# A change to a kernel

A Trainium2 kernel in Tile for eight cores. Each change is traced through the code before it is run; then its result is given, and at the end why.

## The inputs

From the reference program:

~~~python
kernel_name = 'mk_sandwich_d1_jaxref_r4_3895c6'
_drawn_inputs = setup_float32
def setup_float32(seed: int=0):
    np.random.seed(seed)
    _w = jnp.asarray
    def _L0_attn_setup():
        import jax, jax.numpy as jnp
        import numpy as np
        import math
        B, S, D = (4, 512, 256)
        H = 16
        HD = D // H
        DL = 64
        LAMBDA_DECAY = 0.01
        key = jax.random.key(0)
        ks = jax.random.split(key, 8)
        sc = lambda fan_in: 1.0 / math.sqrt(fan_in)
        return {'x': jax.random.normal(ks[0], (B, S, D), dtype=jnp.float32), 'W_q': jax.random.normal(ks[1], (D, D), dtype=jnp.float32) * sc(D), 'W_k': jax.random.normal(ks[2], (D, D), dtype=jnp.float32) * sc(D), 'W_v': jax.random.normal(ks[3], (D, D), dtype=jnp.float32) * sc(D), 'W_o': jax.random.normal(ks[4], (D, D), dtype=jnp.float32) * sc(D), 'W_down_kv': jax.random.normal(ks[5], (D, DL), dtype=jnp.float32) * sc(D), 'W_up_k': jax.random.normal(ks[6], (DL, D), dtype=jnp.float32) * sc(DL), 'W_up_v': jax.random.normal(ks[7], (DL, D), dtype=jnp.float32) * sc(DL)}
    _L0_attn_in = _L0_attn_setup()
    def _L0_ffn_setup():
        import jax, jax.numpy as jnp
        import numpy as np
        HIDDEN = 256
        N_ROUTED = 16
        N_SHARED = 2
        TOP_K = 2
        MID_R = HIDDEN // 4
        MID_S = HIDDEN // 2
        key = jax.random.key(0)
        ks = jax.random.split(key, 8)
        s = 0.02
        return {'x': jax.random.normal(ks[0], (2, 256, HIDDEN), dtype=jnp.float32), 'router_w': jax.random.normal(ks[1], (HIDDEN, N_ROUTED), dtype=jnp.float32) * s, 'wg_r': jax.random.normal(ks[2], (N_ROUTED, HIDDEN, MID_R), dtype=jnp.float32) * s, 'wu_r': jax.random.normal(ks[3], (N_ROUTED, HIDDEN, MID_R), dtype=jnp.float32) * s, 'wd_r': jax.random.normal(ks[4], (N_ROUTED, MID_R, HIDDEN), dtype=jnp.float32) * s, 'wg_s': jax.random.normal(ks[5], (N_SHARED, HIDDEN, MID_S), dtype=jnp.float32) * s, 'wu_s': jax.random.normal(ks[6], (N_SHARED, HIDDEN, MID_S), dtype=jnp.float32) * s, 'wd_s': jax.random.normal(ks[7], (N_SHARED, MID_S, HIDDEN), dtype=jnp.float32) * s}
    _L0_ffn_in = _L0_ffn_setup()
    _d = {'L0_attn_x': _L0_attn_in['x'], 'L0_attn_W_q': _L0_attn_in['W_q'], 'L0_attn_W_k': _L0_attn_in['W_k'], 'L0_attn_W_v': _L0_attn_in['W_v'], 'L0_attn_W_o': _L0_attn_in['W_o'], 'L0_attn_W_down_kv': _L0_attn_in['W_down_kv'], 'L0_attn_W_up_k': _L0_attn_in['W_up_k'], 'L0_attn_W_up_v': _L0_attn_in['W_up_v'], 'L0_ffn_router_w': _L0_ffn_in['router_w'], 'L0_ffn_wg_r': _L0_ffn_in['wg_r'], 'L0_ffn_wu_r': _L0_ffn_in['wu_r'], 'L0_ffn_wd_r': _L0_ffn_in['wd_r'], 'L0_ffn_wg_s': _L0_ffn_in['wg_s'], 'L0_ffn_wu_s': _L0_ffn_in['wu_s'], 'L0_ffn_wd_s': _L0_ffn_in['wd_s']}
    _x0 = _d['L0_attn_x']
    _d['L0_attn_x'] = jax.random.normal(jax.random.fold_in(jax.random.key(0), 1), (2, 2048, 256), dtype=_x0.dtype)
    del _x0
    return _d
def setup_float32(seed=0):
    import zlib
    import numpy as np
    out = dict(_drawn_inputs(seed))
    spreads = {}
    factors = {}
    for name, (base, spread) in spreads.items():
        noise = np.random.default_rng([zlib.crc32(name.encode()), seed]).standard_normal(out[name].shape)
        drawn = base * np.exp(spread * noise) if base else spread * noise
        out[name] = jnp.asarray(drawn.astype(out[name].dtype))
    for name, factor in factors.items():
        out[name] = (out[name] * factor).astype(out[name].dtype)
    return out
def setup_inputs():
    return {k: jnp.asarray(v).astype(jnp.bfloat16) for k, v in setup_float32(0).items()}
~~~

## The kernel

This version passes the check below.

~~~python
import math
from contextlib import ExitStack
import ml_dtypes
import numpy as np
import concourse.bass as bass
from concourse import mybir
F32 = mybir.dt.float32
BF = mybir.dt.bfloat16
U32 = mybir.dt.uint32
ALU = mybir.AluOpType
ACTF = mybir.ActivationFunctionType
AX = mybir.AxisListType
LAM = 0.01
EPS = 1e-5
def input_shard_spec():
    return {"L0_attn_x": ("core_a", None, None)}
def _tables():
    t = np.zeros((4, 128, 12), np.float32)
    lq = math.log(1.0 / 16.0)
    for c in range(4):
        for p in range(128):
            before = p % 32 < 16
            row = [-LAM, lq] if before else [LAM, -LAM * 511 + lq]
            row += [LAM, -LAM * 511] if before else [-LAM, 0.0]
            row += [math.exp(LAM * 511) if before else 0.0, 0.0 if before else math.exp(LAM * 511)]
            for r in (1, 2, 3):
                if c + r < 4:
                    row.append(0.0 if before else math.exp(-LAM * (512 * r - 511)))
                else:
                    row.append(math.exp(-LAM * (512 * (4 - r) - 511)) if before else 0.0)
            t[c, p, : len(row)] = row
    return t
def kernel(tc, ins, outs):
    nc = tc.nc
    np_bf = ml_dtypes.bfloat16
    x = ins["L0_attn_x"]
    out = outs[0]
    tab_d = nc.inline_tensor(_tables(), name="facs")
    ident_d = nc.inline_tensor(np.eye(128).astype(np_bf), name="ident_bf")
    identf_d = nc.inline_tensor(np.eye(128).astype(np.float32), name="ident_f32")
    jj, ii = np.meshgrid(np.arange(128), np.arange(128), indexing="ij")
    dm_d = nc.inline_tensor(np.exp(-2 * LAM * np.maximum(jj - ii, 0)).astype(np.float32), name="dmat")
    sel = np.zeros((16, 8, 128), np.float32)
    for m in range(8):
        sel[2 * m, m, :64] = 1
        sel[2 * m + 1, m, 64:] = 1
    sel_d = nc.inline_tensor(sel.reshape(16, 1024).astype(np_bf), name="selmat")
    with ExitStack() as es:
        wp = es.enter_context(tc.sbuf_pool(name="wp", bufs=1))
        sb = es.enter_context(tc.sbuf_pool(name="sb", bufs=2))
        pp = es.enter_context(tc.sbuf_pool(name="pp", bufs=4))
        pa = es.enter_context(tc.psum_pool(name="pa", bufs=1))
        def W(shape, dt, name):
            return wp.tile(shape, dt, name=name)
        xs = [W([128, 4, 256], BF, f"x{r}") for r in range(4)]
        pid = nc.sync.partition_id()
        def load_x(r):
            nc.sync.dma_start(
                out=xs[r][:],
                in_=x[0, bass.ds(((pid + r) % 4) * 512, 512), :].rearrange("(a p) d -> p a d", p=128),
            )
        wk = W([128, 2, 256], BF, "wk")
        wv = W([128, 2, 256], BF, "wv")
        wq = W([128, 2, 256], BF, "wq")
        wd = W([128, 2, 64], BF, "wd")
        wuk = W([64, 256], BF, "wuk")
        wuv = W([64, 256], BF, "wuv")
        ident = W([128, 128], BF, "ident")
        identf = W([128, 128], F32, "identf")
        tab = W([128, 12], F32, "tab")
        dm = W([128, 1, 128], F32, "dm")
        load_x(0)
        nc.scalar.dma_start(out=wk[:], in_=ins["L0_attn_W_k"][:, :].rearrange("(k p) d -> p k d", p=128))
        nc.scalar.dma_start(out=wv[:], in_=ins["L0_attn_W_v"][:, :].rearrange("(k p) d -> p k d", p=128))
        nc.scalar.dma_start(out=ident[:], in_=ident_d[:, :])
        nc.sync.dma_start(
            out=tab[:], in_=tab_d[bass.ds(pid % 4, 1), :, :].rearrange("a p f -> p (a f)")
        )
        nc.scalar.dma_start(out=wd[:], in_=ins["L0_attn_W_down_kv"][:, :].rearrange("(k p) d -> p k d", p=128))
        nc.scalar.dma_start(out=wq[:], in_=ins["L0_attn_W_q"][:, :].rearrange("(k p) d -> p k d", p=128))
        nc.sync.dma_start(out=wuk[:], in_=ins["L0_attn_W_up_k"][:, :])
        nc.sync.dma_start(out=wuv[:], in_=ins["L0_attn_W_up_v"][:, :])
        load_x(1)
        nc.sync.dma_start(out=dm[:, 0, :], in_=dm_d[:, :])
        load_x(2)
        load_x(3)
        wo = W([128, 2, 256], BF, "wo")
        rw = W([128, 2, 16], BF, "rw")
        wg = W([128, 2, 1280], BF, "wg")
        wu = W([128, 2, 1280], BF, "wu")
        wdn = W([128, 10, 256], BF, "wdn")
        selt = W([16, 1024], BF, "selt")
        nc.sync.dma_start(out=identf[:], in_=identf_d[:, :])
        nc.sync.dma_start(out=wo[:], in_=ins["L0_attn_W_o"][:, :].rearrange("(k p) n -> p k n", p=128))
        nc.sync.dma_start(out=rw[:], in_=ins["L0_ffn_router_w"][:, :].rearrange("(k p) e -> p k e", p=128))
        for dst, r_, s_ in ((wg, "L0_ffn_wg_r", "L0_ffn_wg_s"), (wu, "L0_ffn_wu_r", "L0_ffn_wu_s")):
            for k in range(2):
                nc.sync.dma_start(
                    out=dst[:, k, 0:1024].rearrange("p (e m) -> p e m", m=64),
                    in_=ins[r_][:, k * 128 : (k + 1) * 128, :].rearrange("e p m -> p e m"),
                )
                nc.sync.dma_start(
                    out=dst[:, k, 1024:1280].rearrange("p (e m) -> p e m", m=128),
                    in_=ins[s_][:, k * 128 : (k + 1) * 128, :].rearrange("e p m -> p e m"),
                )
        nc.sync.dma_start(
            out=wdn[:, 0:8, :],
            in_=ins["L0_ffn_wd_r"][:, :, :].rearrange("e m d -> (e m) d").rearrange("(t p) d -> p t d", p=128),
        )
        nc.sync.dma_start(out=wdn[:, 8:10, :], in_=ins["L0_ffn_wd_s"][:, :, :].rearrange("n p d -> p n d"))
        nc.sync.dma_start(out=selt[:], in_=sel_d[:, :])
        es.enter_context(
            tc.manual_schedule(
                engines={
                    mybir.EngineType.PE,
                    mybir.EngineType.Activation,
                    mybir.EngineType.DVE,
                    mybir.EngineType.Pool,
                }
            )
        )
        mhalf = W([128, 4], F32, "mhalf")
        nc.vector.memset(mhalf[:], -0.5)
        warm = W([128, 4], F32, "warm")
        io512 = W([128, 512], F32, "io512")
        nc.gpsimd.iota(io512[:], pattern=[[1, 512]], base=0, channel_multiplier=0, allow_small_or_imprecise_dtypes=True)
        io16 = io512[:, 0:16]
        facq = W([128, 512], F32, "facq")
        fack = W([128, 512], F32, "fack")
        vs = W([128, 16, 16, 32], BF, "vs")
        qs = W([128, 4, 512], BF, "qs")
        kp = W([128, 4, 512], BF, "kp")
        km = W([128, 4, 512], BF, "km")
        ko = W([128, 4, 3, 512], BF, "ko")
        def banks(pool):
            def get(dt=F32):
                return pool.tile([128, 512 if dt == F32 else 1024], dt, name="w", tag="w")[:]
            return get
        def dup(ap):
            p = ap.shape[0]
            n = ap.shape[1] // 16
            return ap.rearrange("p (h d) -> p h d", d=16).unsqueeze(2).to_broadcast([p, n, 2, 16])
        def stats(blocks, name):
            n = len(blocks)
            st = sb.tile([128, n, 6], F32, name=name + "st", tag=f"st{n}", bufs=4)
            mv = sb.tile([128, n, 2], F32, name=name + "mv", tag=f"mv{n}", bufs=8)
            for i in range(n):
                nc.vector.bn_stats(st[:, i, :], blocks[i])
            for i in range(n):
                nc.vector.bn_aggr(mv[:, i, :], st[:, i, :])
            ve = sb.tile([128, n], F32, name=name + "ve", tag=f"ve{n}", bufs=4)
            nc.vector.tensor_scalar(ve[:], mv[:, :, 1], EPS, None, op0=ALU.add)
            rs = sb.tile([128, n], F32, name=name + "rs", tag=f"rs{n}", bufs=8)
            nc.gpsimd.tensor_tensor(rs[:], ve[:], mhalf[:, 0:n], op=ALU.pow)
            return mv, rs
        xns = [W([128, 4, 256], BF, f"xn{r}") for r in range(4)]
        xnT = [W([128, 2, 512], BF, f"xnT{r}") for r in range(4)]
        xst = {}
        def x_stats(r, half):
            xst[r, half] = stats([xs[r][:, 2 * half + i, :] for i in range(2)], "x")
        def x_norm(r, a, eng):
            mv, rs = xst[r, a // 2]
            i = a % 2
            eng.tensor_scalar(
                xns[r][:, a, :], xs[r][:, a, :], mv[:, i, 0:1], rs[:, i : i + 1], op0=ALU.subtract, op1=ALU.mult
            )
        def x_trans(r, half, bk, copy):
            p = bk(BF)
            for k in range(2):
                for i in range(2):
                    a = 2 * half + i
                    nc.tensor.transpose(
                        p[:, k * 256 + i * 128 : k * 256 + i * 128 + 128], xns[r][:, a, k * 128 : (k + 1) * 128], ident[:]
                    )
            copy(
                xnT[r][:, :, half * 256 : half * 256 + 256],
                p[:, 0:512].rearrange("p (k n) -> p k n", k=2),
            )
        wck = W([128, 2, 512], BF, "wck")
        wcv = W([128, 2, 256], BF, "wcv")
        wqd = W([128, 2, 512], BF, "wqd")
        def proj(p, w, r, g, c0, c1):
            for k in range(2):
                nc.tensor.matmul(
                    p[:, 0 : c1 - c0],
                    lhsT=w[:, k, g * 128 : (g + 1) * 128],
                    rhs=xnT[r][:, k, c0:c1],
                    start=k == 0,
                    stop=k == 1,
                )
        def k_out(dst, p, c0, c1, col):
            nc.vector.scalar_tensor_tensor(
                dst, p, tab[:, col : col + 1], fack[:, c0:c1], op0=ALU.mult, op1=ALU.mult
            )
        def prep_k0(g, bk):
            p = bk()
            proj(p, wck, 0, g, 0, 512)
            k_out(kp[:, g, 0:128], p[:, 0:128], 0, 128, 4)
            k_out(km[:, g, 128:512], p[:, 128:512], 128, 512, 5)
        def prep_k0_rest(g, bk):
            p = bk()
            proj(p, wck, 0, g, 128, 512)
            k_out(kp[:, g, 128:512], p[:, 0:384], 128, 512, 4)
        def prep_k(r, g, bk):
            p = bk()
            proj(p, wck, r, g, 0, 512)
            k_out(ko[:, g, r - 1, :], p, 0, 512, 5 + r)
        def prep_q(g, c0, c1, bk):
            p = bk()
            proj(p, wqd, 0, g, c0, c1)
            nc.vector.tensor_tensor(qs[:, g, c0:c1], p[:, 0 : c1 - c0], facq[:, c0:c1], op=ALU.mult)
        def prep_v(r, a2, bk, copy):
            p = bk()
            for a in (2 * a2, 2 * a2 + 1):
                for k in range(2):
                    nc.tensor.matmul(
                        p[:, (a % 2) * 256 : (a % 2) * 256 + 256],
                        lhsT=xnT[r][:, k, a * 128 : (a + 1) * 128],
                        rhs=wcv[:, k, :],
                        start=k == 0,
                        stop=k == 1,
                    )
            copy(
                vs[:, 4 * r + 2 * a2 : 4 * r + 2 * a2 + 2, :, 0:16],
                p.rearrange("p (a h d) -> p a h d", a=2, d=16),
            )
        order = []
        for a in range(4):
            if a < 3:
                order += [(a, g, r, h) for r in range(4) for g in range(4) for h in range(4)]
            else:
                order += [(a, g, r, h) for g in range(4) for r in range(4) for h in range(4)]
        tiles = []
        while order:
            n = 3 - len(tiles) % 2
            tiles.append(order[:n])
            order = order[n:]
        accs = {}
        def qk(ps, t, ti):
            n = 3 - ti % 2
            s = ps.tile([128, n, 512], F32, name="s", tag=f"s{n}")
            pt = pp.tile([128, n, 512], BF, name="p", tag=f"p{n}")
            for kk in range(4):
                for i, (a, g, r, h) in enumerate(t):
                    rows = slice(32 * h, 32 * h + 32)
                    cols = slice(kk * 128, kk * 128 + 128)
                    if r == 0:
                        kt = (kp if kk <= a else km)[rows, g, cols]
                    else:
                        kt = ko[rows, g, r - 1, cols]
                    nc.tensor.matmul(
                        s[:, i, cols], lhsT=kt, rhs=qs[rows, g, a * 128 : (a + 1) * 128], start=True, stop=True
                    )
            own = [i for i, (a, g, r, h) in enumerate(t) if r == 0]
            while own:
                n = sum(1 for i in own if t[i][0] == t[own[0]][0])
                a, i = t[own[0]][0], own[0]
                v = s[:, i : i + n, a * 128 : (a + 1) * 128]
                nc.vector.tensor_tensor(v, v, dm[:].to_broadcast([128, n, 128]), op=ALU.mult)
                own = own[n:]
            nc.scalar.activation(pt[:, 0 : len(t), :], s[:, 0 : len(t), :], ACTF.Exp)
            return pt
        def pv(t, pt):
            done = []
            for kk in range(4):
                for i, (a, g, r, h) in t:
                    if a not in accs:
                        accs[a] = pa.tile([128, 512], F32, name="acc", tag="acc")
                    nc.tensor.matmul(
                        accs[a][32 * h : 32 * h + 32, g * 128 : (g + 1) * 128],
                        lhsT=vs[:, 4 * r + kk, 4 * g + h, :],
                        rhs=pt[:, i, kk * 128 : (kk + 1) * 128],
                        start=(g, r, kk) == (0, 0, 0),
                        stop=(r, kk) == (3, 3),
                        skip_group_check=True,
                    )
            for _, (a, g, r, h) in t:
                if (r, h) == (3, 3):
                    if a == 3:
                        done.append((a, [g]))
                    elif g == 3:
                        done.append((a, [0, 1, 2, 3]))
            return done
        osb = {}
        def norm(a, gs, bk):
            if a not in osb:
                osb[a] = W([128, 256], BF, f"o_{a}")
            g0, n = gs[0], len(gs)
            u = sb.tile([128, 512], F32, name="u", tag="u")
            nc.vector.tensor_copy(u[:, 0 : n * 128], accs[a][:, g0 * 128 : (g0 + n) * 128])
            yield
            p = bk()
            for i in range(n):
                nc.tensor.transpose(p[:, i * 128 : (i + 1) * 128], u[:, i * 128 : (i + 1) * 128], identf[:])
            v = p[:, 0 : n * 128].rearrange("p (h d) -> p h d", d=32)
            rc = sb.tile([128, 16], F32, name="rc", tag="rc")
            nc.vector.reciprocal(rc[:, 0 : 4 * n], v[:, :, 16])
            nc.vector.tensor_tensor(
                osb[a][:, g0 * 64 : (g0 + n) * 64].rearrange("p (h d) -> p h d", d=16),
                v[:, :, 0:16],
                rc[:, 0 : 4 * n].unsqueeze(2).to_broadcast([128, 4 * n, 16]),
                op=ALU.mult,
            )
            yield
        def post(a, bk, tail):
            def T(shape, dt, name):
                return W(shape, dt, f"{name}_{a}")
            p = bk(BF)
            for k in range(2):
                nc.tensor.transpose(p[:, k * 128 : (k + 1) * 128], osb[a][:, k * 128 : (k + 1) * 128], ident[:])
            oT = T([128, 2, 128], BF, "oT")
            nc.vector.tensor_copy(oT[:].rearrange("p k n -> p (k n)"), p[:, 0:256])
            yield
            y = bk()[:, 0:256]
            for k in range(2):
                nc.tensor.matmul(y, lhsT=oT[:, k, :], rhs=wo[:, k, :], start=k == 0, stop=k == 1)
            mv1, rs1 = stats([y], "y")
            yield
            x1s = T([128, 256], F32, "x1s")
            nc.vector.scalar_tensor_tensor(x1s[:], y, rs1[:, 0:1], xs[0][:, a, :], op0=ALU.mult, op1=ALU.add)
            mv, rs = stats([x1s[:]], "z")
            yield
            x2 = T([128, 256], BF, "x2")
            nc.vector.tensor_scalar(x2[:], x1s[:], mv[:, 0, 0:1], rs[:, 0:1], op0=ALU.subtract, op1=ALU.mult)
            nb = T([128, 1], F32, "nb")
            nc.vector.tensor_tensor(nb[:], mv1[:, 0, 0:1], rs1[:, 0:1], op=ALU.mult)
            yield
            p = bk(BF)
            for k in range(2):
                nc.tensor.transpose(p[:, k * 128 : (k + 1) * 128], x2[:, k * 128 : (k + 1) * 128], ident[:])
            x2T = T([128, 2, 128], BF, "x2T")
            nc.vector.tensor_copy(x2T[:].rearrange("p k n -> p (k n)"), p[:, 0:256])
            yield
            def mid(w, m, cnt):
                p = bk()
                for i in range(cnt):
                    for k in range(2):
                        nc.tensor.matmul(
                            p[:, i * 128 : (i + 1) * 128],
                            lhsT=w[:, k, (m + i) * 128 : (m + i + 1) * 128],
                            rhs=x2T[:, k, :],
                            start=k == 0,
                            stop=k == 1,
                        )
                return p[:, 0 : cnt * 128]
            def gate(m, cnt):
                gp = mid(wg, m, cnt)
                w = cnt * 128
                th = sb.tile([128, 512], F32, name="th", tag="th")
                nc.scalar.activation(th[:, 0:w], gp, ACTF.Tanh, scale=0.5)
                t1 = sb.tile([128, 512], BF, name="t1", tag="t1")
                nc.vector.scalar_tensor_tensor(t1[:, 0:w], th[:, 0:w], 1.0, gp, op0=ALU.add, op1=ALU.mult)
                return t1[:, 0:w]
            hT = T([128, 10, 128], BF, "hT")
            lp = bk()[:, 0:16]
            for k in range(2):
                nc.tensor.matmul(lp, lhsT=x2T[:, k, :], rhs=rw[:, k, :], start=k == 0, stop=k == 1)
            mx = T([128, 1], F32, "mx")
            nc.vector.reduce_max(mx[:], lp, axis=AX.X)
            e = T([128, 16], F32, "e")
            nc.vector.tensor_scalar(e[:], lp, mx[:, 0:1], None, op0=ALU.subtract)
            nc.scalar.activation(e[:], e[:], ACTF.Exp)
            t1 = gate(8, 2)
            yield
            up = mid(wu, 8, 2)
            nc.vector.scalar_tensor_tensor(
                hT[:, 8:10, :].rearrange("p a n -> p (a n)"), t1, 0.5, up, op0=ALU.mult, op1=ALU.mult
            )
            top = T([128, 8], F32, "top")
            idx = T([128, 8], U32, "idx")
            sm = T([128, 1], F32, "sm")
            den = T([128, 1], F32, "den")
            idf = T([128, 2], F32, "idf")
            wt = T([128, 2], F32, "wt")
            nc.vector.max_with_indices(top[:], idx[:], e[:])
            nc.vector.reduce_sum(sm[:], e[:], axis=AX.X)
            nc.vector.reduce_sum(den[:], top[:, 0:2], axis=AX.X)
            nc.vector.tensor_copy(idf[:], idx[:, 0:2])
            if not tail:
                yield
            nc.vector.scalar_tensor_tensor(den[:], sm[:], 1e-9, den[:], op0=ALU.mult, op1=ALU.add)
            nc.vector.reciprocal(den[:], den[:])
            nc.vector.tensor_scalar(wt[:], top[:, 0:2], den[:, 0:1], 0.5, op0=ALU.mult, op1=ALU.mult)
            cb = T([128, 2, 16], BF, "cb")
            for j in range(2):
                nc.vector.tensor_scalar(
                    cb[:, j, :], io16, idf[:, j : j + 1], wt[:, j : j + 1], op0=ALU.is_equal, op1=ALU.mult
                )
            comb = T([128, 16], BF, "comb")
            nc.vector.tensor_tensor(comb[:], cb[:, 0, :], cb[:, 1, :], op=ALU.add)
            combT = T([16, 128], BF, "combT")
            yield
            for m in (0, 4):
                t1 = gate(m, 4)
                if m == 0:
                    p = bk(BF)
                    nc.tensor.transpose(p[0:16, 0:128], comb[:], ident[:])
                    nc.vector.tensor_copy(combT[:], p[0:16, 0:128])
                yield
                up = mid(wu, m, 4)
                t2 = sb.tile([128, 512], BF, name="t2", tag="t2")
                nc.vector.tensor_tensor(t2[:], t1, up, op=ALU.mult)
                yield
                cp = bk()
                for i in range(4):
                    nc.tensor.matmul(
                        cp[:, i * 128 : (i + 1) * 128],
                        lhsT=selt[:, (m + i) * 128 : (m + i + 1) * 128],
                        rhs=combT[:, :],
                        start=True,
                        stop=True,
                    )
                nc.vector.tensor_tensor(hT[:, m : m + 4, :].rearrange("p a n -> p (a n)"), t2[:], cp, op=ALU.mult)
                yield
            y = bk()[:, 0:256]
            for j, m in enumerate((8, 9, 0, 1, 2, 3, 4, 5, 6, 7)):
                nc.tensor.matmul(y, lhsT=hT[:, m, :], rhs=wdn[:, m, :], start=j == 0, stop=j == 9)
                if j == 5:
                    yield
            mv2, rs2 = stats([y], "y")
            yield
            t0 = T([128, 256], F32, "t0")
            nc.vector.scalar_tensor_tensor(t0[:], y, rs2[:, 0:1], x1s[:], op0=ALU.mult, op1=ALU.add)
            nc.vector.scalar_tensor_tensor(nb[:], mv2[:, 0, 0:1], rs2[:, 0:1], nb[:], op0=ALU.mult, op1=ALU.add)
            fin = T([128, 256], BF, "fin")
            nc.vector.tensor_scalar(fin[:], t0[:], nb[:, 0:1], None, op0=ALU.subtract)
            every = T([128, 8, 256], BF, "every")
            with tc.collective(replica_groups=[list(range(8))], shared_outs=[every[:]], sems=1) as cc:
                (recv,) = cc.sems
                cc.remote_dma_broadcast_einops(every[:], fin[:], remote_sem=recv, repeat="R p f -> S p R f")
                cc.wait_inc(recv, 16, acquire=[every[:]])
            o = out[:, :, :].rearrange("z s d -> (z s) d").rearrange("(r a p) d -> p r a d", r=8, p=128)
            nc.sync.dma_start(out=o[:, :, a, :], in_=every[:])
            yield
        V, S, G = nc.vector, nc.scalar, nc.gpsimd
        with tc.psum_pool(name="pw", bufs=7) as pw:
            bk = banks(pw)
            S.activation(warm[:], mhalf[:], ACTF.Exp)
            pj = bk()
            def warmup(n):
                for _ in range(n):
                    nc.tensor.matmul(
                        pj[:, 0:256], lhsT=wk[:, 0, 0:128], rhs=wv[:, 0, :], start=True, stop=True, skip_group_check=True
                    )
            wkvT = W([128, 2, 256], BF, "wkvT")
            p = bk()
            for dt_ in range(2):
                for k in range(2):
                    o = p[:, dt_ * 256 + k * 128 : dt_ * 256 + (k + 1) * 128]
                    nc.tensor.matmul(o, lhsT=wk[:, k, dt_ * 128 : (dt_ + 1) * 128], rhs=ident[:], start=True, stop=False)
                    nc.tensor.matmul(o, lhsT=wv[:, k, dt_ * 128 : (dt_ + 1) * 128], rhs=ident[:], start=False, stop=True)
            S.copy(wkvT[:].rearrange("p a b -> p (a b)"), p)
            S.activation(fack[:], io512[:], ACTF.Exp, bias=tab[:, 3:4], scale=tab[:, 2:3])
            x_stats(0, 0)
            x_stats(0, 1)
            wcT = W([64, 256], BF, "wcT")
            warmup(2)
            p = bk()
            for dt_ in range(2):
                nc.tensor.matmul(p[0:64, 0:256], lhsT=wd[:, dt_, :], rhs=wkvT[:, dt_, :], start=dt_ == 0, stop=dt_ == 1)
            S.copy(wcT[:], p[0:64, 0:256])
            S.activation(facq[:], io512[:], ACTF.Exp, bias=tab[:, 1:2], scale=tab[:, 0:1])
            warmup(2)
            pw0, pw1, pwv = bk(), bk(), bk()
            nc.tensor.matmul(pw0, lhsT=wcT[:, 0:128], rhs=dup(wuk[:]), start=True, stop=True)
            nc.tensor.matmul(pw1, lhsT=wcT[:, 128:256], rhs=dup(wuk[:]), start=True, stop=True)
            S.copy(wck[:, 0, :], pw0)
            for a in range(4):
                x_norm(0, a, V)
            x_trans(0, 0, bk, S.copy)
            S.copy(wck[:, 1, :], pw1)
            x_trans(0, 1, bk, V.tensor_copy)
            for k in range(2):
                nc.tensor.matmul(
                    pwv[:, k * 256 : (k + 1) * 256], lhsT=wcT[:, k * 128 : (k + 1) * 128], rhs=wuv[:], start=True, stop=True
                )
            S.copy(
                wqd[:].rearrange("p k n -> p (k n)").rearrange("p (h t d) -> p h t d", t=2, d=16),
                dup(wq[:].rearrange("p k n -> p (k n)")),
            )
            G.memset(vs[:, 0:4, :, 16:32], 1.0)
            x_stats(1, 0)
            x_stats(1, 1)
            prep_k0(0, bk)
            p = bk()
            for g in range(4):
                proj(p[:, g * 128 : (g + 1) * 128], wqd, 0, g, 0, 128)
            V.tensor_tensor(
                qs[:, :, 0:128],
                p.rearrange("p (g n) -> p g n", g=4),
                facq[:, 0:128].unsqueeze(1).to_broadcast([128, 4, 128]),
                op=ALU.mult,
            )
            S.copy(wcv[:].rearrange("p k n -> p (k n)"), pwv)
        for a in range(4):
            x_norm(1, a, G)
        G.memset(vs[:, 4:8, :, 16:32], 1.0)
        bg = []
        def at(pos, f, *args):
            bg.append((pos, lambda: f(*args)))
        with tc.psum_pool(name="ps", bufs=1, reuse_waits="tile") as ps:
            def bk(dt=F32):
                return ps.tile([128, 512 if dt == F32 else 1024], dt, name="m", tag="m", bufs=2)[:]
            at(0, prep_k0, 1, bk)
            at(1, prep_k0, 2, bk)
            at(1, prep_v, 0, 0, bk, S.copy)
            at(2, prep_v, 0, 1, bk, S.copy)
            at(2.5, prep_k0, 3, bk)
            for r in (1, 2, 3):
                b = 6.4 * r
                if r < 3:
                    def ahead(r=r):
                        x_stats(r + 1, 0)
                        x_stats(r + 1, 1)
                        for a in range(4):
                            x_norm(r + 1, a, G)
                        G.memset(vs[:, 4 * (r + 1) : 4 * (r + 2), :, 16:32], 1.0)
                    at(b - 5, ahead)
                at(b - 5, x_trans, r, 0, bk, V.tensor_copy)
                at(b - 4.2, x_trans, r, 1, bk, V.tensor_copy)
                at(b - 3.2, prep_k, r, 0, bk)
                at(b - 2, prep_k, r, 1, bk)
                at(b - 1, prep_v, r, 0, bk, V.tensor_copy)
                at(b, prep_v, r, 1, bk, V.tensor_copy)
                at(b + 0.8, prep_k, r, 2, bk)
                at(b + 2.4, prep_k, r, 3, bk)
            for g in range(4):
                at(21.5 + g, prep_q, g, 128, 512, bk)
                at(22 + g, prep_k0_rest, g, bk)
            bg.sort(key=lambda e: e[0])
            gens = []
            pend = []
            def chain(*gs):
                for g_ in gs:
                    yield from g_
            def drain():
                t, pt = pend.pop(0)
                for piece in sorted({b[0] for b in t}):
                    for a, gs in pv([(i, b) for i, b in enumerate(t) if b[0] == piece], pt):
                        nrm = norm(a, gs, bk)
                        next(nrm)
                        gens.append(chain(nrm, post(a, bk, False)) if a < 3 else nrm)
            for ti, t in enumerate(tiles):
                pend.append((t, qk(ps, t, ti)))
                while bg and bg[0][0] <= ti:
                    bg.pop(0)[1]()
                if gens and next(gens[0], 1) == 1:
                    gens.pop(0)
                    if gens:
                        next(gens[0])
                if len(pend) > 2:
                    drain()
            while pend:
                drain()
            for gen in gens:
                for _ in gen:
                    pass
        with tc.psum_pool(name="pt", bufs=7, reuse_waits="tile") as ptail:
            for _ in post(3, banks(ptail), True):
                pass
~~~

## The check

Each version is built for the chip and then run in the instruction-level simulator with its race detector on. The run must end, and the outputs must be finite and agree with the reference within bounds. A version can fail by a data race, a semaphore race, a deadlock, NaN or inf, wrong values, a read of memory that it has not written, or a refusal by the build. The simulator fills memory that was never written with NaN and refuses most reads of bytes that still belong to an earlier tile. Tile gives a tile its slot at its first write; tiles of one tag take their slots in the order in which the code first writes them, while other ready work may be reordered; a deadlock over slots is found when the kernel is built.

## Change 1, to the kernel above

~~~diff
--- before.py
+++ after.py
@@ -49,7 +49,6 @@
         wp = es.enter_context(tc.sbuf_pool(name="wp", bufs=1))
         sb = es.enter_context(tc.sbuf_pool(name="sb", bufs=2))
         pp = es.enter_context(tc.sbuf_pool(name="pp", bufs=4))
-        pa = es.enter_context(tc.psum_pool(name="pa", bufs=1))
         def W(shape, dt, name):
             return wp.tile(shape, dt, name=name)
         xs = [W([128, 4, 256], BF, f"x{r}") for r in range(4)]
@@ -121,6 +120,8 @@
         )
         mhalf = W([128, 4], F32, "mhalf")
         nc.vector.memset(mhalf[:], -0.5)
+        zero = W([128, 128], BF, "zero")
+        nc.vector.memset(zero[:], 0.0)
         warm = W([128, 4], F32, "warm")
         io512 = W([128, 512], F32, "io512")
         nc.gpsimd.iota(io512[:], pattern=[[1, 512]], base=0, channel_multiplier=0, allow_small_or_imprecise_dtypes=True)
@@ -195,20 +196,27 @@
         def prep_k0(g, bk):
             p = bk()
             proj(p, wck, 0, g, 0, 512)
-            k_out(kp[:, g, 0:128], p[:, 0:128], 0, 128, 4)
+            k_out(kp[:, g, 0:256], p[:, 0:256], 0, 256, 4)
             k_out(km[:, g, 128:512], p[:, 128:512], 128, 512, 5)
         def prep_k0_rest(g, bk):
             p = bk()
-            proj(p, wck, 0, g, 128, 512)
-            k_out(kp[:, g, 128:512], p[:, 0:384], 128, 512, 4)
+            proj(p, wck, 0, g, 256, 512)
+            k_out(kp[:, g, 256:512], p[:, 0:256], 256, 512, 4)
         def prep_k(r, g, bk):
             p = bk()
             proj(p, wck, r, g, 0, 512)
             k_out(ko[:, g, r - 1, :], p, 0, 512, 5 + r)
-        def prep_q(g, c0, c1, bk):
-            p = bk()
-            proj(p, wqd, 0, g, c0, c1)
-            nc.vector.tensor_tensor(qs[:, g, c0:c1], p[:, 0 : c1 - c0], facq[:, c0:c1], op=ALU.mult)
+        def prep_q(g0, half, bk):
+            p = bk()
+            c = slice(half * 256, half * 256 + 256)
+            for g in range(2):
+                proj(p[:, g * 256 : (g + 1) * 256], wqd, 0, g0 + g, c.start, c.stop)
+            nc.vector.tensor_tensor(
+                qs[:, g0 : g0 + 2, c],
+                p.rearrange("p (g n) -> p g n", g=2),
+                facq[:, c].unsqueeze(1).to_broadcast([128, 2, 256]),
+                op=ALU.mult,
+            )
         def prep_v(r, a2, bk, copy):
             p = bk()
             for a in (2 * a2, 2 * a2 + 1):
@@ -224,15 +232,14 @@
                 vs[:, 4 * r + 2 * a2 : 4 * r + 2 * a2 + 2, :, 0:16],
                 p.rearrange("p (a h d) -> p a h d", a=2, d=16),
             )
-        order = []
-        for a in range(4):
-            if a < 3:
-                order += [(a, g, r, h) for r in range(4) for g in range(4) for h in range(4)]
-            else:
-                order += [(a, g, r, h) for g in range(4) for r in range(4) for h in range(4)]
+        order = [(a, g, r, h) for r in range(4) for g in range(4) for a in range(2) for h in range(4)]
+        first = len(order)
+        order += [(a, g, r, h) for a in (2, 3) for g in range(4) for r in range(4) for h in range(4)]
         tiles = []
         while order:
             n = 3 - len(tiles) % 2
+            if sum(map(len, tiles)) < first:
+                n = min(n, first - sum(map(len, tiles)))
             tiles.append(order[:n])
             order = order[n:]
         accs = {}
@@ -260,12 +267,12 @@
                 own = own[n:]
             nc.scalar.activation(pt[:, 0 : len(t), :], s[:, 0 : len(t), :], ACTF.Exp)
             return pt
-        def pv(t, pt):
+        def pv(t, pt, pa):
             done = []
             for kk in range(4):
                 for i, (a, g, r, h) in t:
                     if a not in accs:
-                        accs[a] = pa.tile([128, 512], F32, name="acc", tag="acc")
+                        accs[a] = pa.tile([128, 512], F32, name="acc", tag=f"acc{a % 2 if a < 2 else 0}")
                     nc.tensor.matmul(
                         accs[a][32 * h : 32 * h + 32, g * 128 : (g + 1) * 128],
                         lhsT=vs[:, 4 * r + kk, 4 * g + h, :],
@@ -274,6 +281,9 @@
                         stop=(r, kk) == (3, 3),
                         skip_group_check=True,
                     )
+            nc.tensor.matmul(
+                accs[a][:, 0:256], lhsT=zero[:], rhs=wv[:, 0, :], start=False, stop=False, skip_group_check=True
+            )
             for _, (a, g, r, h) in t:
                 if (r, h) == (3, 3):
                     if a == 3:
@@ -482,15 +492,7 @@
             x_stats(1, 0)
             x_stats(1, 1)
             prep_k0(0, bk)
-            p = bk()
-            for g in range(4):
-                proj(p[:, g * 128 : (g + 1) * 128], wqd, 0, g, 0, 128)
-            V.tensor_tensor(
-                qs[:, :, 0:128],
-                p.rearrange("p (g n) -> p g n", g=4),
-                facq[:, 0:128].unsqueeze(1).to_broadcast([128, 4, 128]),
-                op=ALU.mult,
-            )
+            prep_q(0, 0, bk)
             S.copy(wcv[:].rearrange("p k n -> p (k n)"), pwv)
         for a in range(4):
             x_norm(1, a, G)
@@ -498,16 +500,40 @@
         bg = []
         def at(pos, f, *args):
             bg.append((pos, lambda: f(*args)))
-        with tc.psum_pool(name="ps", bufs=1, reuse_waits="tile") as ps:
-            def bk(dt=F32):
-                return ps.tile([128, 512 if dt == F32 else 1024], dt, name="m", tag="m", bufs=2)[:]
-            at(0, prep_k0, 1, bk)
-            at(1, prep_k0, 2, bk)
-            at(1, prep_v, 0, 0, bk, S.copy)
-            at(2, prep_v, 0, 1, bk, S.copy)
-            at(2.5, prep_k0, 3, bk)
+        def chain(*gs):
+            for g_ in gs:
+                yield from g_
+        def one(pool, tag):
+            def get(dt=F32):
+                return pool.tile([128, 512 if dt == F32 else 1024], dt, name=tag, tag=tag)[:]
+            return get
+        gens = []
+        pend = []
+        def drain(pool):
+            t, pt = pend.pop(0)
+            for piece in sorted({b[0] for b in t}):
+                for a, gs in pv([(i, b) for i, b in enumerate(t) if b[0] == piece], pt, pool):
+                    bk = one(pool, f"m{a % 2}") if a > 1 else lambda *dt, a=a: late[a](*dt)
+                    nrm = norm(a, gs, bk)
+                    next(nrm)
+                    gens.append(chain(nrm, post(a, bk, False)) if a < 3 else nrm)
+        def step(i):
+            if len(gens) > i and next(gens[i], 1) == 1:
+                gens.pop(i)
+        late = {}
+        es2 = ExitStack()
+        ps = es2.enter_context(tc.psum_pool(name="ps", bufs=1, reuse_waits="tile"))
+        ntiles = sum(1 for t in tiles if t[0][0] < 2)
+        with tc.psum_pool(name="pa", bufs=1, reuse_waits="tile") as pa:
+            bk = one(pa, "m")
+            at(0, prep_v, 0, 0, bk, S.copy)
+            at(1, prep_v, 0, 1, bk, S.copy)
+            at(1.5, prep_k0, 1, bk)
+            at(2, prep_q, 2, 0, bk)
+            at(3, prep_k0, 2, bk)
+            at(5, prep_k0, 3, bk)
             for r in (1, 2, 3):
-                b = 6.4 * r
+                b = 12.8 * r
                 if r < 3:
                     def ahead(r=r):
                         x_stats(r + 1, 0)
@@ -515,46 +541,50 @@
                         for a in range(4):
                             x_norm(r + 1, a, G)
                         G.memset(vs[:, 4 * (r + 1) : 4 * (r + 2), :, 16:32], 1.0)
-                    at(b - 5, ahead)
-                at(b - 5, x_trans, r, 0, bk, V.tensor_copy)
-                at(b - 4.2, x_trans, r, 1, bk, V.tensor_copy)
-                at(b - 3.2, prep_k, r, 0, bk)
-                at(b - 2, prep_k, r, 1, bk)
-                at(b - 1, prep_v, r, 0, bk, V.tensor_copy)
-                at(b, prep_v, r, 1, bk, V.tensor_copy)
-                at(b + 0.8, prep_k, r, 2, bk)
-                at(b + 2.4, prep_k, r, 3, bk)
+                    at(b - 6, ahead)
+                at(b - 8, x_trans, r, 0, bk, V.tensor_copy)
+                at(b - 6.8, x_trans, r, 1, bk, V.tensor_copy)
+                at(b - 5, prep_k, r, 0, bk)
+                at(b - 3, prep_k, r, 1, bk)
+                at(b - 1.8, prep_v, r, 0, bk, V.tensor_copy)
+                at(b - 0.8, prep_v, r, 1, bk, V.tensor_copy)
+                at(b + 2, prep_k, r, 2, bk)
+                at(b + 4, prep_k, r, 3, bk)
             for g in range(4):
-                at(21.5 + g, prep_q, g, 128, 512, bk)
-                at(22 + g, prep_k0_rest, g, bk)
+                at(33 + 4 * g, prep_k0_rest, g, bk)
+            for g in range(2):
+                at(35 + 4 * g, prep_q, 2 * g, 1, bk)
             bg.sort(key=lambda e: e[0])
-            gens = []
-            pend = []
-            def chain(*gs):
-                for g_ in gs:
-                    yield from g_
-            def drain():
-                t, pt = pend.pop(0)
-                for piece in sorted({b[0] for b in t}):
-                    for a, gs in pv([(i, b) for i, b in enumerate(t) if b[0] == piece], pt):
-                        nrm = norm(a, gs, bk)
-                        next(nrm)
-                        gens.append(chain(nrm, post(a, bk, False)) if a < 3 else nrm)
-            for ti, t in enumerate(tiles):
+            for ti, t in enumerate(tiles[:ntiles]):
                 pend.append((t, qk(ps, t, ti)))
                 while bg and bg[0][0] <= ti:
                     bg.pop(0)[1]()
-                if gens and next(gens[0], 1) == 1:
-                    gens.pop(0)
-                    if gens:
-                        next(gens[0])
                 if len(pend) > 2:
-                    drain()
+                    drain(pa)
+            assert not bg
+            ti = ntiles
+            while pend and pend[0][0][0][0] < 2:
+                if ti < ntiles + 2:
+                    pend.append((tiles[ti], qk(ps, tiles[ti], ti)))
+                    ti += 1
+                drain(pa)
+        with tc.psum_pool(name="pb", bufs=1, reuse_waits="tile") as pb:
+            late[0], late[1] = one(pb, "m0"), one(pb, "m1")
+            while ti < len(tiles):
+                t = tiles[ti]
+                pend.append((t, qk(ps, t, ti)))
+                step(0)
+                if ti % 2:
+                    step(1)
+                if len(pend) > 2:
+                    drain(pb)
+                ti += 1
             while pend:
-                drain()
+                drain(pb)
             for gen in gens:
                 for _ in gen:
                     pass
+        es2.close()
         with tc.psum_pool(name="pt", bufs=7, reuse_waits="tile") as ptail:
             for _ in post(3, banks(ptail), True):
                 pass
~~~

### Trace

1. Hunks in order.
 - `pa` leaves the outer stack, so its one bank is free during `pw`.
 - New `zero` [128,128] BF, 256 B per partition, memset by Vector.
 - `prep_k0` writes `kp[:, g, 0:256]`; `prep_k0_rest` writes 256:512; `prep_q(g0, half, bk)` handles two g and 256 columns.
 - `order` becomes (r, g, a in 0..1, h) for 128 blocks, then a = 2, 3 as (g, r, h); tile lengths are clipped at `first`.
 - `pv` takes a pool, uses tags `acc0`/`acc1`, and adds a zero matmul on `accs[a][:, 0:256]`.
 - The head calls `prep_q(0, 0, bk)`.
 - Pools become `ps` over both phases, `pa` (m, acc0, acc1), then `pb` (m0, m1, acc0); the background positions and the generator stepping change.

2. Tile lengths. Tiles 0..49 hold 25·5 = 125 blocks. Tile 50 is even, so n = min(3, 128−125) = 3, and the sum is 128. `ntiles` counts tiles 0..50, which is 51. The second half starts at odd tile 51 with 2 blocks. Tile 101 reaches 255 and tile 102 holds one block. `qk` allocates 3 there and its Exp reads `0:len(t)`, so no unwritten part is read.

3. Banks. `ps` has s3 (3) and s2 (2), five in all. `pa` adds m, acc0 and acc1, which makes eight. After it closes, `pb` adds m0, m1 and acc0 (a = 2 and 3 both give `acc0`), again eight. `pw` and `pt` take seven each. Nothing overflows.

4. Are keys and queries ready at each `qk`? Work at position p runs after `qk` of tile ceil(p).
 - g=1 starts at block 8, in tile 3. `prep_k0` 1 (1.5) runs at ti=2, and `prep_q(0,0)` already gave g 0 and 1.
 - g=2 starts at block 16, in tile 6 (blocks 15..17). `prep_q(2,0)` runs at 2 and `prep_k0` 2 at 3.
 - g=3 starts at block 24, in tile 9. `prep_k0` 3 runs at 5.
 - r=1 starts at block 32, in tile 12 (30..32). `prep_k(1,0)` is at 7.8, so ti=8. The later ones run at 10, 15 and 17, against needs at tiles 16, 19 and 22.
 - r=2 starts in tile 25; its `prep_k` 0 runs at 21. Block 80 is in tile 32; `prep_k` 2 runs at 28.
 - r=3 starts in tile 38; its `prep_k` 0 runs at 34.
 For a ≤ 1, `kk <= a` reads `kp` only up to column 256, and `km` is read from 128 on; both are written. Blocks with a=2 start at tile 51, and the last background position is 45, so `assert not bg` holds too.

5. Values and transposes. `prep_v(0,·)` runs at ti 0 and 1; the first drain is at ti=2. r=1 values come at 11 and 12, and their first `pv` is at ti=14. r=2 comes at 24 and 25, with `pv` at 27; r=3 at 37 and 38, with `pv` at 40. `x_trans(2,0)` at 17.6 follows `ahead` for r=2 at 6.8. `x_trans(3,0)` at 30.4 follows `ahead` at 19.6. `x_trans(1,0)` follows the `x_norm(1, a, G)` loop. Everything is written before it is read.

6. Diagonal factor. A tile has at most 3 blocks and `a` changes every 4, so the `own` loop sees at most two runs, each contiguous. The slice `i : i + n` is right, with columns `a*128`.

7. Does the zero matmul harm sums? After tile 0, quadrants 0..2 of acc0 have started (h=0..2) and quadrant 3 has not. The matmul has `start=False`, M=128, columns 0:256. In quadrants 0..2, columns 0:128 have their bits set and gain 0. Columns 128:256 have clear bits, so they become 0 with bits set, and g=1 later adds to 0. In quadrant 3 anything may result. Tile 1 then issues h=3 with `start=(0,0,0)`, which clears that quadrant over the whole bank, as the Trainium skill's page "PSUM — Partial Sum Buffer" states. Columns 0:128 are overwritten, and g=1 overwrites 128:256. Tile 1 also starts acc1 with h=0 only, and tile 2 starts h=1..3, with the same result. `wv` is finite and `zero` is written first, so the product is 0.

8. Can it touch unwritten or foreign bytes? In quadrant 3 above, and in quadrants 2 and 3 of `accs[2]` after tile 51, an accumulate meets bytes that this tile has not written. Where an earlier matmul left bits set, the add uses old content; where bits are clear, it overwrites. No Vector read occurs before the later start matmul replaces them, so nothing reaches `u`. Whether the simulator counts the PSUM add as a refused read is not shown by the printed lines. This remains the main risk.

9. Read after `stop=False`. The last zero matmul precedes `tensor_copy(u...)` on the same tile and is tracked as a write to it, so the copy waits. The Trainium skill's PSUM page allows a synchronised read of a partial sum. The zero matmul and `pv` both use K=128 rows, so row tiles do not differ in the acc bank. In `qk`, each `i` has its own bank and one h, so row tiles are not mixed there.

10. Can one-buffer m tags deadlock under the written order? In `post`, `lp` is last read by the `e` subtraction, before `gate`. `gp` is last read by `t1`, before `up` or the transpose tile. `cp` ends before the next gate. Final `y` crosses yields with no other `bk()` between. So each generator holds at most one m tile. In phase 1 each background function also takes at most one.

11. Can two generators share a tag? A chain needs 19 nexts (one for norm, 17 for post yields, one to end). `a=0` is stepped at ti 53..71. `a=1` gets nine odd steps, 53..69, then 72..81. `a=2` completes in tile 76, drained at 78; it steps at 79 (m0, free since 71), then 82..99. `a=3` g=0 completes in tile 82, drained at 84, stepping m1 at 85, after `a=1` ended at 81. g=1 is drained at 91 and stepped at 93; g=2 is drained at 97 and stepped at 100. No two live generators share m0 or m1.

12. Other slots. `u` has 2 buffers: `a=2` reuses the slot of `a=0` (stepped at 53); g=0 reuses that of `a=1`; g=1 reuses that of `a=2`, stepped at 79; g=2 reuses that of g=0, freed at 85. `t1`: `a=0` allocates at 59, 62 and 65; `a=1` at 65, consumed at 67, so two slots suffice. `mv1` with 8 covers the few statistics held. `pt` has 4 per tag with at most 3 pending.

13. Phase change. After ti=50, `pend` holds 49 and 50. The while loop adds 51 and drains 49, then adds 52 and drains 50, and stops because the head has a=2. `next(nrm)` copies both accumulators before `pa` closes and calls no `bk`. `late` is set before the first step. Collectives stay in order 0, 1, 2, 3, each with its own `every`.

14. Weighing. Readiness, banks, slots and sums all close. The riskiest access is the zero matmul over quadrants not yet started, made harmless by `start=(g, r, kk) == (0, 0, 0)` for each h before any read. A simulator refusal or NaN alarm on that add is possible but not shown. The forecast is a pass.

Verdict before the run: it passes the check (chance of passing: 77 in 100).

### Result

The version read memory that it had not written, or went out of bounds.

~~~text
concourse.bass_interp.WorkerFailure: Worker process crashed during simulation: 1 (exit code 1), 2 (exit code 1), 3 (exit code 1), 4 (exit code 1), 5 (exit code 1), 6 (exit code 1), 7 (exit code 1), 8 (exit code 1)
Worker 1 raised RuntimeError: Attempt to read data for psum tensor acc_365 (id: 18) accessed memory that's potentially conflicting with
- w_273 (line 138, id: 9)
(The other workers' errors are in this exception's `raised`, and on stderr.)
~~~

## Trying a fix

Step 8 names this fault: the zero matmul in `pv` reads `acc_365` (id 18) where it is unwritten, and those bytes still belong to `w_273` (line 138, id 9). The whole bank must be started and written before any add, which also covers later g columns.

~~~diff
--- before.py
+++ after.py
@@ -274,9 +274,12 @@
                     if a not in accs:
                         accs[a] = pa.tile([128, 512], F32, name="acc", tag=f"acc{a % 2 if a < 2 else 0}")
+                        nc.tensor.matmul(
+                            accs[a][:], lhsT=zero[:], rhs=wck[:, 0, :], start=True, stop=False, skip_group_check=True
+                        )
                     nc.tensor.matmul(
                         accs[a][32 * h : 32 * h + 32, g * 128 : (g + 1) * 128],
                         lhsT=vs[:, 4 * r + kk, 4 * g + h, :],
                         rhs=pt[:, i, kk * 128 : (kk + 1) * 128],
-                        start=(g, r, kk) == (0, 0, 0),
+                        start=False,
                         stop=(r, kk) == (3, 3),
                         skip_group_check=True,
~~~

One starting matmul per accumulator writes zeros to all 128 partitions and 512 columns and sets every bit, so later adds meet only the tile's own bytes. `wck` is finite and written in the head, and no bank or slot is added. The remaining risk is a fault hidden behind the early stop, such as the copy after a matmul with `stop=False` or the handover from `pa` to `pb`; both look sound on the printed lines. Chance of passing: 85 in 100.

The patched version passed the check.

The run confirms that the access is accepted once the bank is started, and the patch cures the fault for the check; the patched version was not run on a chip. "The whole bank must be started" is too strong: a zero matmul kept to started quadrants and columns would also avoid the read. The patch gives up only the per-quadrant starts, for one more matmul per accumulator. No other place needs mending.

## Why change 1 failed

A matmul with `start=False` adds where the bit is set (the Trainium skill's PSUM page), and the check refuses most reads of an earlier tile's bytes. Before the change, `pa` kept its own bank outside `pw`, and each matmul touched one quadrant, which it started itself or which an earlier one had started. The zero matmul spans all four quadrants, some of them not yet started in the new tile, in a bank that `pw` had used. On a chip the h = 3 start clears quadrant 3 and the next zero matmul writes 128:256 before `u` is copied. Not run.

On a chip. Only the checker objects to this; by the code and the pages no harm to the result on a chip follows (not run).

The trace in hindsight. Step 8 went wrong. It found the exact access, "an accumulate meets bytes that this tile has not written", and even "the add uses old content". It then held that a refusal "is not shown by the printed lines". The check's text says that the simulator refuses most reads of bytes that still belong to an earlier tile, and an add on a set bit is such a read. The absence of a later Vector read, which step 8 gave, answers whether the values are right, not whether the access is allowed.

Step 3 counted eight banks and stopped. It did not ask who had used the accumulator banks: seven in `pw`, then three in `pa`, forces an overlap of at least two.

Step 7's final sums are right, but it passed over the fault with "In quadrant 3 anything may result". Its words "g=1 overwrites 128:256" are also false: the zero matmul at the end of tile 1's a = 0 piece has by then written zeros there and set the bits, so g = 1 adds to zeros, with the same sum. Step 14 repeated the error by ranking the refusal as merely possible. The counts in steps 2, 4 and 11 hold on a recount.

To carry over. When a matmul with `start=False` is added over a PSUM tile, check that every quadrant and column it covers was started in that tile, or had its bits cleared there, especially if the tile's pool has just reused another pool's banks. Harmless final values do not make the accumulate's read legal for the checker.
